# A change to a kernel

A Trainium2 kernel in Tile for eight cores. Each change is traced through the code before it is run; then its result is given, and at the end why.

## The inputs

From the reference program:

~~~python
kernel_name = 'mk_flamingo_gated_d1_seqx_r8_65349a'
~~~

The reference program's inputs, by name, type and shape, before any split over the cores:

~~~text
x: bfloat16 [32, 128, 128]
ctx_1024: bfloat16 [32, 128, 128]
mask_BxS2_ff0: bfloat16 [32, 128]
g_xattn: bfloat16 [1]
g_ffn: bfloat16 [1]
L0_xattn_wq: bfloat16 [128, 128]
L0_xattn_bq: bfloat16 [128]
L0_xattn_wk: bfloat16 [128, 128]
L0_xattn_bk: bfloat16 [128]
L0_xattn_wv: bfloat16 [128, 128]
L0_xattn_bv: bfloat16 [128]
L0_xattn_wo: bfloat16 [128, 128]
L0_xattn_bo: bfloat16 [128]
L0_ffn_gate_w: bfloat16 [128, 8]
L0_ffn_w1: bfloat16 [8, 128, 512]
L0_ffn_w3: bfloat16 [8, 128, 512]
L0_ffn_w2: bfloat16 [8, 512, 128]
~~~

## The kernel

This version passes the check below.

~~~python
import numpy as np
import ml_dtypes
import concourse.bass as bass
from concourse import mybir
from concourse.libnrt import PhysicalAddress, get_dma_mask_from_physical, logical_to_physical_core_id
AX = ("core_a", "core_b", "hbm")
BF = mybir.dt.bfloat16
F32 = mybir.dt.float32
U32 = mybir.dt.uint32
ALU = mybir.AluOpType
ACT = mybir.ActivationFunctionType
NB, S, D, H, DK, E, F = 4, 128, 128, 16, 8, 8, 512
NC = F // 128
def input_shard_spec():
    return {"x": (AX, None, None), "ctx_1024": (AX, None, None), "mask_BxS2_ff0": (AX, None)}
def send_mask(src, dst):
    full = get_dma_mask_from_physical(src, dst)
    engines = [i for i in range(16) if full >> i & 1]
    if len(engines) > 8:
        engines = engines[::2]
    return sum(1 << i for i in engines)
def constants():
    i = np.arange(128)
    window = (np.abs(i[:, None] - i[None, :]) <= 32) | (i[:, None] < 16) | (i[None, :] < 16)
    neg = np.where(window, 0.0, -30000.0)
    cb = np.concatenate([np.eye(128), neg], 1).astype(ml_dtypes.bfloat16)
    hm = ((i[:, None] // 8) % 4 == np.arange(4)[None, :]).astype(np.float32)
    io = np.tile(np.arange(8, dtype=np.float32), (128, 1))
    cf = np.concatenate([np.eye(128, dtype=np.float32), hm, io], 1).astype(np.float32)
    return cb, cf
def kernel(tc, ins, outs):
    nc = tc.nc
    out = outs[0]
    ov = out.rearrange("(r b) t d -> b t r d", b=NB)
    cb_np, cf_np = constants()
    cb_d, cf_d = nc.inline_tensor(cb_np, name="const_bf"), nc.inline_tensor(cf_np, name="const_f32")
    V, A, P, T, SP = nc.vector, nc.scalar, nc.gpsimd, nc.tensor, nc.sync
    with (
        tc.sbuf_pool(name="const", bufs=1) as cst,
        tc.sbuf_pool(name="keep", bufs=1) as keep,
        tc.sbuf_pool(name="work", bufs=3) as wk,
        tc.psum_pool(name="big", bufs=5) as pbig,
        tc.psum_pool(name="misc", bufs=3) as pmisc,
    ):
        X = cst.tile([128, NB, D], BF, name="X")
        C = cst.tile([128, NB, D], BF, name="C")
        CB = cst.tile([128, 256], BF, name="CB")
        CF = cst.tile([128, 140], F32, name="CF")
        WQ = cst.tile([128, 128], BF, name="WQ")
        WK = cst.tile([128, 128], BF, name="WK")
        WV = cst.tile([128, 128], BF, name="WV")
        WO = cst.tile([128, 128], BF, name="WO")
        GW = cst.tile([128, 8], BF, name="GW")
        MK = cst.tile([128, NB], BF, name="MK")
        BQ = cst.tile([128, 1], BF, name="BQ")
        BK = cst.tile([128, 1], BF, name="BK")
        BV = cst.tile([128, 1], BF, name="BV")
        BO = cst.tile([1, 128], BF, name="BO")
        GG = cst.tile([128, 2], BF, name="GG")
        W1 = cst.tile([128, E, F], BF, name="W1")
        W3 = cst.tile([128, E, F], BF, name="W3")
        W2 = cst.tile([128, E, NC, D], BF, name="W2")
        SP.dma_start(out=X[:], in_=ins["x"].rearrange("b t d -> t b d"))
        A.dma_start(out=CB[:], in_=cb_d[:])
        A.dma_start(out=C[:], in_=ins["ctx_1024"].rearrange("b t d -> t b d"))
        SP.dma_start(out=WK[:], in_=ins["L0_xattn_wk"][:])
        SP.dma_start(out=WQ[:], in_=ins["L0_xattn_wq"][:])
        P.dma_start(out=BK[:], in_=ins["L0_xattn_bk"][:].unsqueeze(1))
        P.dma_start(out=BQ[:], in_=ins["L0_xattn_bq"][:].unsqueeze(1))
        A.dma_start(out=WV[:], in_=ins["L0_xattn_wv"][:])
        P.dma_start(out=MK[:], in_=ins["mask_BxS2_ff0"].rearrange("b s -> s b"))
        SP.dma_start(out=CF[:], in_=cf_d[:])
        P.dma_start(out=GG[:, 0:1], in_=ins["g_xattn"][:].unsqueeze(0).broadcast_to([128, 1]))
        P.dma_start(out=GG[:, 1:2], in_=ins["g_ffn"][:].unsqueeze(0).broadcast_to([128, 1]))
        SP.dma_start(out=WO[:], in_=ins["L0_xattn_wo"][:])
        P.dma_start(out=BV[:], in_=ins["L0_xattn_bv"][:].unsqueeze(1))
        P.dma_start(out=BO[:], in_=ins["L0_xattn_bo"][:].unsqueeze(0))
        P.dma_start(out=GW[:], in_=ins["L0_ffn_gate_w"][:])
        for lo, hi in ((0, 2), (2, 8)):
            SP.dma_start(out=W1[:, lo:hi], in_=ins["L0_ffn_w1"][lo:hi].rearrange("e d f -> d e f"))
            SP.dma_start(out=W3[:, lo:hi], in_=ins["L0_ffn_w3"][lo:hi].rearrange("e d f -> d e f"))
            SP.dma_start(out=W2[:, lo:hi], in_=ins["L0_ffn_w2"][lo:hi].rearrange("e (p c) d -> p e c d", c=NC))
        IDB, NEG = CB[:, 0:128], CB[:, 128:256]
        IDF, HM, IOT = CF[:, 0:128], CF[:, 128:132], CF[:, 132:140]
        G = [keep.tile([128, 8, D], BF, name=f"G{b}") for b in range(NB)]
        HALF = cst.tile([128, 1], F32, name="HALF")
        P.memset(HALF[:], -0.5)
        ONES = cst.tile([1, 128], BF, name="ONES")
        P.memset(ONES[:], 1.0)
        for b in range(NB):
            P.memset(G[b][:], 0.0)
        TG = cst.tile([128, 2], F32, name="TG")
        EM = cst.tile([128, NB], F32, name="EM")
        A.activation(TG[:], GG[:], ACT.Tanh)
        A.activation(EM[:], MK[:], ACT.Exp)
        TGH = cst.tile([128, 1], F32, name="TGH")
        P.tensor_scalar(TGH[:], TG[:, 1:2], 0.5, None, ALU.mult)
        XT = cst.tile([128, NB, 128], BF, name="XT")
        CT = cst.tile([128, NB, 128], BF, name="CT")
        XN = cst.tile([128, NB, D], BF, name="XN")
        st = cst.tile([128, NB, 6], F32, name="st")
        mv = cst.tile([128, NB, 2], F32, name="mv")
        rs = cst.tile([128, NB], F32, name="rs")
        ct_ps = pmisc.tile([128, NB, 128], BF, name="ct_ps", tag="m")
        for b in range(NB):
            T.transpose(ct_ps[:, b], C[:, b], IDB)
        A.copy(CT[:], ct_ps[:])
        def rstd(dst, var):
            P.tensor_scalar(dst, var, 1e-5, None, ALU.add)
            P.tensor_tensor(dst, dst, HALF[:].broadcast_to(list(dst.shape)), ALU.pow)
        for b in range(NB):
            V.bn_stats(st[:, b], X[:, b])
            V.bn_aggr(mv[:, b], st[:, b])
        for h in range(2):
            rstd(rs[:, 2 * h:2 * h + 2], mv[:, 2 * h:2 * h + 2, 1])
        for h in range(2):
            xt_ps = pmisc.tile([128, 2, 128], BF, name="xt_ps", tag="m")
            for b in (2 * h, 2 * h + 1):
                V.tensor_scalar(XN[:, b], X[:, b], mv[:, b, 0:1], rs[:, b:b + 1], ALU.subtract, ALU.mult)
                T.transpose(xt_ps[:, b - 2 * h], XN[:, b], IDB)
            V.tensor_copy(XT[:, 2 * h:2 * h + 2], xt_ps[:])
        KT = cst.tile([128, NB, 128], BF, name="KT")
        QT = cst.tile([128, NB, 128], BF, name="QT")
        QX = cst.tile([128, NB, 4, 128], BF, name="QX")
        VX = cst.tile([128, NB, H, DK + 1], BF, name="VX")
        k_ps = pbig.tile([128, NB, 128], F32, name="k_ps", tag="b")
        T.matmul(k_ps[:], WK[:], CT[:], start=True, stop=True)
        A.activation(KT[:], k_ps[:], ACT.Identity, bias=BK[:])
        v_ps = pbig.tile([128, NB, 128], F32, name="v_ps", tag="b")
        for b in range(NB):
            T.matmul(v_ps[:, b], CT[:, b], WV[:], start=True, stop=True)
            V.tensor_scalar(VX[:, b, :, 0:DK], v_ps[:, b].rearrange("p (h k) -> p h k", h=H), EM[:, b:b + 1], None, ALU.mult)
        P.tensor_copy(VX[:, :, :, DK], EM[:].unsqueeze(2).broadcast_to([128, NB, H]))
        for h in range(2):
            hb = slice(2 * h, 2 * h + 2)
            q_ps = pbig.tile([128, 2, 128], F32, name="q_ps", tag="b")
            T.matmul(q_ps[:], WQ[:], XT[:, hb], start=True, stop=True)
            A.activation(QT[:, hb], q_ps[:], ACT.Identity, bias=BQ[:])
            for v in range(4):
                V.tensor_scalar(QX[:, hb, v], QT[:, hb], HM[:, v:v + 1], None, ALU.mult)
        X1 = cst.tile([128, NB, D], F32, name="X1")
        BVB = cst.tile([128, 128], BF, name="BVB")
        BR = cst.tile([128, 128], F32, name="BR")
        WOF = cst.tile([128, 128], F32, name="WOF")
        GWF = cst.tile([128, 8], F32, name="GWF")
        P.tensor_copy(WOF[:], WO[:])
        P.tensor_copy(GWF[:], GW[:])
        P.tensor_copy(BVB[:], BV[:].broadcast_to([128, 128]))
        b_ps = pmisc.tile([128, 128], F32, name="b_ps", tag="m")
        T.matmul(b_ps[:], BVB[:], WO[:], start=True, stop=False)
        T.matmul(b_ps[:], ONES[:], BO[:], start=False, stop=True)
        V.tensor_scalar(BR[:], b_ps[:], TG[:, 0:1], None, ALU.mult)
        P.tensor_tensor(X1[:], X[:], BR[:].unsqueeze(1).broadcast_to([128, NB, 128]), ALU.add)
        RD = cst.tile([128, NB, H], F32, name="RD")
        ACC = cst.tile([128, NB, D], F32, name="ACC")
        ACC2 = cst.tile([128, NB, D], F32, name="ACC2")
        NT = cst.tile([128, NB, 128], BF, name="NT")
        GWT = cst.tile([128, NB, E], F32, name="GWT")
        last_exp = None
        for b in range(NB):
            PT = wk.tile([128, 4, 4, 128], BF, name="PT")
            for g in range(4):
                s_ps = pbig.tile([128, 4, 128], F32, name="s_ps", tag="b")
                T.matmul(s_ps[:], IDB, NEG.unsqueeze(1).broadcast_to([128, 4, 128]), start=True, stop=False)
                rows = slice(32 * g, 32 * g + 32)
                T.matmul(s_ps[:], KT[rows, b], QX[rows, b], start=False, stop=True)
                last_exp = A.activation(PT[:, g], s_ps[:], ACT.Exp, scale=float(1.0 / np.sqrt(DK)))
            o_ps = pmisc.tile([128, H, DK + 1], F32, name="o_ps", tag="m")
            for h in range(H):
                T.matmul(o_ps[:, h], PT[:, h // 4, h % 4], VX[:, b, h], start=True, stop=True)
            V.reciprocal(RD[:, b], o_ps[:, :, DK])
            O = wk.tile([128, H, DK], F32, name="O")
            V.tensor_tensor(O[:], o_ps[:, :, 0:DK], RD[:, b].unsqueeze(2).broadcast_to([128, H, DK]), ALU.mult)
            ot_ps = pmisc.tile([128, 128], F32, name="ot_ps", tag="m")
            T.transpose(ot_ps[:], O[:].rearrange("p h k -> p (h k)"), IDF)
            OT = wk.tile([128, 128], F32, name="OT")
            V.tensor_copy(OT[:], ot_ps[:])
            w_ps = pmisc.tile([128, 128], F32, name="w_ps", tag="m")
            T.matmul(w_ps[:], OT[:], WOF[:], start=True, stop=True)
            V.scalar_tensor_tensor(ACC[:, b], w_ps[:], TG[:, 0:1], X1[:, b], ALU.mult, ALU.add)
            st2 = wk.tile([128, 6], F32, name="st2")
            mv2 = wk.tile([128, 2], F32, name="mv2")
            rs2 = wk.tile([128, 1], F32, name="rs2")
            V.bn_stats(st2[:], ACC[:, b])
            V.bn_aggr(mv2[:], st2[:])
            rstd(rs2[:], mv2[:, 1:2])
            N2 = wk.tile([128, 128], F32, name="N2")
            V.tensor_scalar(N2[:], ACC[:, b], mv2[:, 0:1], rs2[:], ALU.subtract, ALU.mult)
            n_ps = pmisc.tile([128, 128], F32, name="n_ps", tag="m")
            T.transpose(n_ps[:], N2[:], IDF)
            V.tensor_copy(NT[:, b], n_ps[:])
            NTF = wk.tile([128, 128], F32, name="NTF")
            A.copy(NTF[:], n_ps[:])
            l_ps = pmisc.tile([128, 8], F32, name="l_ps", tag="m")
            T.matmul(l_ps[:], NTF[:], GWF[:], start=True, stop=True)
            lg = wk.tile([128, 8], F32, name="lg")
            V.tensor_copy(lg[:], l_ps[:])
            top = wk.tile([128, 8], F32, name="top")
            V.max(top[:], lg[:])
            idx = wk.tile([128, 8], U32, name="idx")
            V.max_index(idx[:], top[:], lg[:])
            idf = wk.tile([128, 2], F32, name="idf")
            P.tensor_copy(idf[:], idx[:, 0:2])
            dl = wk.tile([128, 1], F32, name="dl")
            P.tensor_tensor(dl[:], top[:, 0:1], top[:, 1:2], ALU.subtract)
            th = wk.tile([128, 1], F32, name="th")
            A.activation(th[:], dl[:], ACT.Tanh, scale=0.5)
            ww = wk.tile([128, 2], F32, name="ww")
            P.tensor_scalar(ww[:, 0:1], th[:], 1.0, TGH[:], ALU.add, ALU.mult)
            P.tensor_tensor(ww[:, 1:2], TG[:, 1:2], ww[:, 0:1], ALU.subtract)
            g0 = wk.tile([128, 8], F32, name="g0")
            g1 = wk.tile([128, 8], F32, name="g1")
            P.tensor_scalar(g0[:], IOT, idf[:, 0:1], ww[:, 0:1], ALU.is_equal, ALU.mult)
            P.tensor_scalar(g1[:], IOT, idf[:, 1:2], ww[:, 1:2], ALU.is_equal, ALU.mult)
            P.tensor_tensor(GWT[:, b], g0[:], g1[:], ALU.add)
        R = cst.tile([128, NB, D], BF, name="R")
        with tc.collective(replica_groups=[list(range(8))], shared_outs=[g[:] for g in G], sems=NB) as cc:
            for b in range(NB):
                for e in range(E):
                    h1 = pbig.tile([128, NC, 128], F32, name="h1", tag="b")
                    h3 = pbig.tile([128, NC, 128], F32, name="h3", tag="b")
                    w1v = W1[:, e].rearrange("d (p c) -> d c p", c=NC)
                    w3v = W3[:, e].rearrange("d (p c) -> d c p", c=NC)
                    for c in range(NC):
                        T.matmul(h1[:, c], w1v[:, c], NT[:, b], start=True, stop=True)
                    for c in range(NC):
                        T.matmul(h3[:, c], w3v[:, c], NT[:, b], start=True, stop=True)
                    sl = wk.tile([128, NC, 128], BF, name="sl")
                    with tc.issue_after(last_exp.ins):
                        A.activation(sl[:], h1[:], ACT.Silu)
                    hh = wk.tile([128, NC, 128], BF, name="hh")
                    V.tensor_tensor(hh[:], h3[:], sl[:], ALU.mult)
                    y = pmisc.tile([128, 128], F32, name="y", tag="m")
                    for c in range(NC):
                        T.matmul(y[:], hh[:, c], W2[:, e, c], start=(c == 0), stop=(c == NC - 1))
                    if e % 2 == 0:
                        V.scalar_tensor_tensor(ACC[:, b], y[:], GWT[:, b, e:e + 1], ACC[:, b], ALU.mult, ALU.add)
                    else:
                        ya = wk.tile([128, 128], F32, name="ya")
                        dst = ACC2[:, b] if e == 1 else ya[:]
                        A.activation(dst, y[:], ACT.Copy, scale=GWT[:, b, e:e + 1])
                        if e > 1:
                            P.tensor_tensor(ACC2[:, b], ACC2[:, b], ya[:], ALU.add)
                V.tensor_tensor(R[:, b], ACC[:, b], ACC2[:, b], ALU.add)
                for arm in tc.SwitchCoreId([mybir.EngineType.Pool]):
                    rank = arm.logical % 8
                    if rank == 0:
                        cc.wait_entry_barrier(synchronizes=[G[b][:]])
                        P.tensor_copy(G[b][:, 0, :], R[:, b])
                        cc.wait_inc(cc.sems[b], 7 * 8, acquire=[G[b][:]])
                    else:
                        root = logical_to_physical_core_id(arm.logical - rank, arm.node_id_4, trn_type="TRN2")
                        pa = PhysicalAddress.from_phys(root, node_id=arm.node_id_4)
                        cc.remote_dma(G[b][:, rank, :], R[:, b], remote_sem=cc.sems[b], pid=pa.pnc,
                                      routing_id=pa.rid, dma_engine_mask=send_mask(arm.pa.phys, root))
                SP.dma_start(out=ov[b], in_=G[b][:])
~~~

## The check

Each version is built for the chip and then run in the instruction-level simulator with its race detector on. The run must end, and the outputs must be finite and agree with the reference within bounds. A version can fail by a data race, a semaphore race, a deadlock, NaN or inf, wrong values, a read of memory that it has not written, or a refusal by the build. The simulator fills memory that was never written with NaN and refuses most reads of bytes that still belong to an earlier tile. Tile gives a tile its slot at its first write; tiles of one tag take their slots in the order in which the code first writes them, while other ready work may be reordered; a deadlock over slots is found when the kernel is built. The race detector takes semaphore waits and drains, with what follows from them, as order. Queue order serves between TensorE's matmuls and transposes, except in the row-tile case below; on another engine it does not order a compute instruction's write after an earlier compute instruction's read, whatever the distance. It also counts as data races, when nothing orders them, two engines on one PSUM bank and 32-partition quadrant, reads included; two matmuls from different row tiles of one tiling mode into one bank and quadrant; and two Pool instructions in which different Q7 cores both read or both write the same 16 partitions, the cores being counted from each operand's start partition. A wait on an engine's compute instruction covers its earlier compute instructions. Most reads of SBUF or PSUM bytes last written under another tensor's name are refused, padding included.

## Change 1, to the kernel above

~~~diff
--- before.py
+++ after.py
@@ -22,8 +22,8 @@
 def constants():
     i = np.arange(128)
     window = (np.abs(i[:, None] - i[None, :]) <= 32) | (i[:, None] < 16) | (i[None, :] < 16)
-    neg = np.where(window, 0.0, -30000.0)
-    cb = np.concatenate([np.eye(128), neg], 1).astype(ml_dtypes.bfloat16)
+    keep = window.astype(np.float32)
+    cb = np.concatenate([np.eye(128), keep], 1).astype(ml_dtypes.bfloat16)
     hm = ((i[:, None] // 8) % 4 == np.arange(4)[None, :]).astype(np.float32)
     io = np.tile(np.arange(8, dtype=np.float32), (128, 1))
     cf = np.concatenate([np.eye(128, dtype=np.float32), hm, io], 1).astype(np.float32)
@@ -37,182 +37,169 @@
     V, A, P, T, SP = nc.vector, nc.scalar, nc.gpsimd, nc.tensor, nc.sync
     with (
         tc.sbuf_pool(name="const", bufs=1) as cst,
-        tc.sbuf_pool(name="keep", bufs=1) as keep,
         tc.sbuf_pool(name="work", bufs=3) as wk,
         tc.psum_pool(name="big", bufs=5) as pbig,
         tc.psum_pool(name="misc", bufs=3) as pmisc,
     ):
-        X = cst.tile([128, NB, D], BF, name="X")
-        C = cst.tile([128, NB, D], BF, name="C")
-        CB = cst.tile([128, 256], BF, name="CB")
-        CF = cst.tile([128, 140], F32, name="CF")
-        WQ = cst.tile([128, 128], BF, name="WQ")
-        WK = cst.tile([128, 128], BF, name="WK")
-        WV = cst.tile([128, 128], BF, name="WV")
-        WO = cst.tile([128, 128], BF, name="WO")
-        GW = cst.tile([128, 8], BF, name="GW")
-        MK = cst.tile([128, NB], BF, name="MK")
-        BQ = cst.tile([128, 1], BF, name="BQ")
-        BK = cst.tile([128, 1], BF, name="BK")
-        BV = cst.tile([128, 1], BF, name="BV")
-        BO = cst.tile([1, 128], BF, name="BO")
-        GG = cst.tile([128, 2], BF, name="GG")
-        W1 = cst.tile([128, E, F], BF, name="W1")
-        W3 = cst.tile([128, E, F], BF, name="W3")
-        W2 = cst.tile([128, E, NC, D], BF, name="W2")
-        SP.dma_start(out=X[:], in_=ins["x"].rearrange("b t d -> t b d"))
-        A.dma_start(out=CB[:], in_=cb_d[:])
+        def sb(shape, dt, name):
+            return cst.tile(shape, dt, name=name)
+        X = [sb([128, 2, D], BF, f"X{h}") for h in range(2)]
+        C = sb([128, NB, D], BF, "C")
+        CB, CF = sb([128, 256], BF, "CB"), sb([128, 140], F32, "CF")
+        WQ, WK, WV, WO = (sb([128, 128], BF, n) for n in ("WQ", "WK", "WV", "WO"))
+        GW, MK = sb([128, 8], BF, "GW"), sb([128, NB], BF, "MK")
+        BQ, BK, BV = (sb([128, 1], BF, n) for n in ("BQ", "BK", "BV"))
+        BO, GG = sb([1, 128], BF, "BO"), sb([128, 2], BF, "GG")
+        W1, W3 = sb([128, E, F], BF, "W1"), sb([128, E, F], BF, "W3")
+        W2 = sb([128, E, NC, D], BF, "W2")
+        xv = ins["x"].rearrange("b t d -> t b d")
+        SP.dma_start(out=X[0][:], in_=xv[:, 0:2])
         A.dma_start(out=C[:], in_=ins["ctx_1024"].rearrange("b t d -> t b d"))
-        SP.dma_start(out=WK[:], in_=ins["L0_xattn_wk"][:])
+        SP.dma_start(out=CB[:], in_=cb_d[:])
+        A.dma_start(out=WK[:], in_=ins["L0_xattn_wk"][:])
+        P.dma_start(out=BK[:], in_=ins["L0_xattn_bk"][:].unsqueeze(1))
+        SP.dma_start(out=X[1][:], in_=xv[:, 2:4])
+        A.dma_start(out=WV[:], in_=ins["L0_xattn_wv"][:])
         SP.dma_start(out=WQ[:], in_=ins["L0_xattn_wq"][:])
-        P.dma_start(out=BK[:], in_=ins["L0_xattn_bk"][:].unsqueeze(1))
-        P.dma_start(out=BQ[:], in_=ins["L0_xattn_bq"][:].unsqueeze(1))
-        A.dma_start(out=WV[:], in_=ins["L0_xattn_wv"][:])
         P.dma_start(out=MK[:], in_=ins["mask_BxS2_ff0"].rearrange("b s -> s b"))
+        SP.dma_start(out=BQ[:], in_=ins["L0_xattn_bq"][:].unsqueeze(1))
         SP.dma_start(out=CF[:], in_=cf_d[:])
         P.dma_start(out=GG[:, 0:1], in_=ins["g_xattn"][:].unsqueeze(0).broadcast_to([128, 1]))
         P.dma_start(out=GG[:, 1:2], in_=ins["g_ffn"][:].unsqueeze(0).broadcast_to([128, 1]))
         SP.dma_start(out=WO[:], in_=ins["L0_xattn_wo"][:])
-        P.dma_start(out=BV[:], in_=ins["L0_xattn_bv"][:].unsqueeze(1))
-        P.dma_start(out=BO[:], in_=ins["L0_xattn_bo"][:].unsqueeze(0))
-        P.dma_start(out=GW[:], in_=ins["L0_ffn_gate_w"][:])
+        SP.dma_start(out=BV[:], in_=ins["L0_xattn_bv"][:].unsqueeze(1))
+        SP.dma_start(out=BO[:], in_=ins["L0_xattn_bo"][:].unsqueeze(0))
+        SP.dma_start(out=GW[:], in_=ins["L0_ffn_gate_w"][:])
         for lo, hi in ((0, 2), (2, 8)):
             SP.dma_start(out=W1[:, lo:hi], in_=ins["L0_ffn_w1"][lo:hi].rearrange("e d f -> d e f"))
             SP.dma_start(out=W3[:, lo:hi], in_=ins["L0_ffn_w3"][lo:hi].rearrange("e d f -> d e f"))
             SP.dma_start(out=W2[:, lo:hi], in_=ins["L0_ffn_w2"][lo:hi].rearrange("e (p c) d -> p e c d", c=NC))
-        IDB, NEG = CB[:, 0:128], CB[:, 128:256]
+        IDB, WM = CB[:, 0:128], CB[:, 128:256]
         IDF, HM, IOT = CF[:, 0:128], CF[:, 128:132], CF[:, 132:140]
-        G = [keep.tile([128, 8, D], BF, name=f"G{b}") for b in range(NB)]
-        HALF = cst.tile([128, 1], F32, name="HALF")
-        P.memset(HALF[:], -0.5)
-        ONES = cst.tile([1, 128], BF, name="ONES")
-        P.memset(ONES[:], 1.0)
-        for b in range(NB):
-            P.memset(G[b][:], 0.0)
-        TG = cst.tile([128, 2], F32, name="TG")
-        EM = cst.tile([128, NB], F32, name="EM")
-        A.activation(TG[:], GG[:], ACT.Tanh)
-        A.activation(EM[:], MK[:], ACT.Exp)
-        TGH = cst.tile([128, 1], F32, name="TGH")
-        P.tensor_scalar(TGH[:], TG[:, 1:2], 0.5, None, ALU.mult)
-        XT = cst.tile([128, NB, 128], BF, name="XT")
-        CT = cst.tile([128, NB, 128], BF, name="CT")
-        XN = cst.tile([128, NB, D], BF, name="XN")
-        st = cst.tile([128, NB, 6], F32, name="st")
-        mv = cst.tile([128, NB, 2], F32, name="mv")
-        rs = cst.tile([128, NB], F32, name="rs")
+        HALF, ONES, warm = sb([128, 2], F32, "HALF"), sb([1, 128], BF, "ONES"), sb([128, 2], F32, "warm")
+        V.memset(HALF[:], -0.5)
+        V.memset(ONES[:], 1.0)
+        A.activation(warm[:], HALF[:], ACT.Exp)
+        CT, XT = sb([128, NB, 128], BF, "CT"), sb([128, NB, 128], BF, "XT")
+        KT, QT = sb([128, NB, 128], BF, "KT"), sb([128, NB, 128], BF, "QT")
+        QX, VX = sb([128, NB, 4, 128], BF, "QX"), sb([128, NB, H, DK + 1], BF, "VX")
+        XN = sb([128, NB, D], BF, "XN")
+        st, mv, rs = sb([128, NB, 6], F32, "st"), sb([128, NB, 2], F32, "mv"), sb([128, NB], F32, "rs")
+        TG, EM, TGH = sb([128, 2], F32, "TG"), sb([128, NB], F32, "EM"), sb([128, 1], F32, "TGH")
+        def rstd(dst, var):
+            P.tensor_scalar(dst, var, 1e-5, None, ALU.add)
+            P.tensor_tensor(dst, dst, HALF[:, 0:dst.shape[1]], ALU.pow)
+        for h in range(2):
+            for b in (2 * h, 2 * h + 1):
+                V.bn_stats(st[:, b], X[h][:, b - 2 * h])
+                V.bn_aggr(mv[:, b], st[:, b])
+            rstd(rs[:, 2 * h:2 * h + 2], mv[:, 2 * h:2 * h + 2, 1])
         ct_ps = pmisc.tile([128, NB, 128], BF, name="ct_ps", tag="m")
         for b in range(NB):
             T.transpose(ct_ps[:, b], C[:, b], IDB)
         A.copy(CT[:], ct_ps[:])
-        def rstd(dst, var):
-            P.tensor_scalar(dst, var, 1e-5, None, ALU.add)
-            P.tensor_tensor(dst, dst, HALF[:].broadcast_to(list(dst.shape)), ALU.pow)
-        for b in range(NB):
-            V.bn_stats(st[:, b], X[:, b])
-            V.bn_aggr(mv[:, b], st[:, b])
-        for h in range(2):
-            rstd(rs[:, 2 * h:2 * h + 2], mv[:, 2 * h:2 * h + 2, 1])
-        for h in range(2):
-            xt_ps = pmisc.tile([128, 2, 128], BF, name="xt_ps", tag="m")
-            for b in (2 * h, 2 * h + 1):
-                V.tensor_scalar(XN[:, b], X[:, b], mv[:, b, 0:1], rs[:, b:b + 1], ALU.subtract, ALU.mult)
-                T.transpose(xt_ps[:, b - 2 * h], XN[:, b], IDB)
-            V.tensor_copy(XT[:, 2 * h:2 * h + 2], xt_ps[:])
-        KT = cst.tile([128, NB, 128], BF, name="KT")
-        QT = cst.tile([128, NB, 128], BF, name="QT")
-        QX = cst.tile([128, NB, 4, 128], BF, name="QX")
-        VX = cst.tile([128, NB, H, DK + 1], BF, name="VX")
         k_ps = pbig.tile([128, NB, 128], F32, name="k_ps", tag="b")
         T.matmul(k_ps[:], WK[:], CT[:], start=True, stop=True)
         A.activation(KT[:], k_ps[:], ACT.Identity, bias=BK[:])
-        v_ps = pbig.tile([128, NB, 128], F32, name="v_ps", tag="b")
-        for b in range(NB):
-            T.matmul(v_ps[:, b], CT[:, b], WV[:], start=True, stop=True)
-            V.tensor_scalar(VX[:, b, :, 0:DK], v_ps[:, b].rearrange("p (h k) -> p h k", h=H), EM[:, b:b + 1], None, ALU.mult)
-        P.tensor_copy(VX[:, :, :, DK], EM[:].unsqueeze(2).broadcast_to([128, NB, H]))
         for h in range(2):
             hb = slice(2 * h, 2 * h + 2)
+            xt_ps = pmisc.tile([128, 2, 128], BF, name="xt_ps", tag="m")
+            for b in (2 * h, 2 * h + 1):
+                V.tensor_scalar(XN[:, b], X[h][:, b - 2 * h], mv[:, b, 0:1], rs[:, b:b + 1], ALU.subtract, ALU.mult)
+                T.transpose(xt_ps[:, b - 2 * h], XN[:, b], IDB)
+            V.tensor_copy(XT[:, hb], xt_ps[:])
             q_ps = pbig.tile([128, 2, 128], F32, name="q_ps", tag="b")
             T.matmul(q_ps[:], WQ[:], XT[:, hb], start=True, stop=True)
             A.activation(QT[:, hb], q_ps[:], ACT.Identity, bias=BQ[:])
             for v in range(4):
                 V.tensor_scalar(QX[:, hb, v], QT[:, hb], HM[:, v:v + 1], None, ALU.mult)
-        X1 = cst.tile([128, NB, D], F32, name="X1")
-        BVB = cst.tile([128, 128], BF, name="BVB")
-        BR = cst.tile([128, 128], F32, name="BR")
-        WOF = cst.tile([128, 128], F32, name="WOF")
-        GWF = cst.tile([128, 8], F32, name="GWF")
-        P.tensor_copy(WOF[:], WO[:])
-        P.tensor_copy(GWF[:], GW[:])
-        P.tensor_copy(BVB[:], BV[:].broadcast_to([128, 128]))
-        b_ps = pmisc.tile([128, 128], F32, name="b_ps", tag="m")
-        T.matmul(b_ps[:], BVB[:], WO[:], start=True, stop=False)
-        T.matmul(b_ps[:], ONES[:], BO[:], start=False, stop=True)
-        V.tensor_scalar(BR[:], b_ps[:], TG[:, 0:1], None, ALU.mult)
-        P.tensor_tensor(X1[:], X[:], BR[:].unsqueeze(1).broadcast_to([128, NB, 128]), ALU.add)
-        RD = cst.tile([128, NB, H], F32, name="RD")
-        ACC = cst.tile([128, NB, D], F32, name="ACC")
-        ACC2 = cst.tile([128, NB, D], F32, name="ACC2")
-        NT = cst.tile([128, NB, 128], BF, name="NT")
-        GWT = cst.tile([128, NB, E], F32, name="GWT")
+        A.activation(EM[:], MK[:], ACT.Exp)
+        v_ps = pbig.tile([128, NB, 128], F32, name="v_ps", tag="b")
+        for b in range(NB):
+            T.matmul(v_ps[:, b], CT[:, b], WV[:], start=True, stop=True)
+        for b in range(NB):
+            V.tensor_scalar(VX[:, b, :, 0:DK], v_ps[:, b].rearrange("p (h k) -> p h k", h=H), EM[:, b:b + 1], None, ALU.mult)
+        P.tensor_copy(VX[:, :, :, DK], EM[:].unsqueeze(2).broadcast_to([128, NB, H]))
+        X1, BVB = sb([128, NB, D], F32, "XRES"), sb([128, 128], BF, "BVB")
+        BR, WOF, GWF = sb([128, 128], F32, "BR"), sb([128, 128], F32, "WOF"), sb([128, 8], F32, "GWF")
+        def residual():
+            A.activation(TG[:], GG[:], ACT.Tanh)
+            P.tensor_scalar(TGH[:], TG[:, 1:2], 0.5, None, ALU.mult)
+            P.tensor_copy(BVB[:], BV[:].broadcast_to([128, 128]))
+            P.tensor_copy(WOF[:], WO[:])
+            P.tensor_copy(GWF[:], GW[:])
+            b_ps = pmisc.tile([128, 128], F32, name="b_ps", tag="m")
+            T.matmul(b_ps[:], BVB[:], WO[:], start=True, stop=False)
+            T.matmul(b_ps[:], ONES[:], BO[:], start=False, stop=True)
+            V.tensor_scalar(BR[:], b_ps[:], TG[:, 0:1], None, ALU.mult)
+            for h in range(2):
+                P.tensor_tensor(X1[:, 2 * h:2 * h + 2], X[h][:], BR[:].unsqueeze(1).broadcast_to([128, 2, 128]), ALU.add)
+        RD = sb([128, NB, H], F32, "RD")
+        ACC, ACC2 = sb([128, NB, D], F32, "ACC"), sb([128, NB, D], F32, "ACC2")
+        NT, GWT = sb([128, NB, 128], BF, "NT"), sb([128, NB, E], F32, "GWT")
+        PT = {}
         last_exp = None
-        for b in range(NB):
-            PT = wk.tile([128, 4, 4, 128], BF, name="PT")
+        def scores(b):
+            nonlocal last_exp
+            PT[b] = wk.tile([128, 4, 4, 128], BF, name="PT")
             for g in range(4):
                 s_ps = pbig.tile([128, 4, 128], F32, name="s_ps", tag="b")
-                T.matmul(s_ps[:], IDB, NEG.unsqueeze(1).broadcast_to([128, 4, 128]), start=True, stop=False)
                 rows = slice(32 * g, 32 * g + 32)
-                T.matmul(s_ps[:], KT[rows, b], QX[rows, b], start=False, stop=True)
-                last_exp = A.activation(PT[:, g], s_ps[:], ACT.Exp, scale=float(1.0 / np.sqrt(DK)))
-            o_ps = pmisc.tile([128, H, DK + 1], F32, name="o_ps", tag="m")
+                T.matmul(s_ps[:], KT[rows, b], QX[rows, b], start=True, stop=True)
+                last_exp = A.activation(PT[b][:, g], s_ps[:], ACT.Exp, scale=float(1.0 / np.sqrt(DK)))
+                V.tensor_tensor(PT[b][:, g], PT[b][:, g], WM.unsqueeze(1).broadcast_to([128, 4, 128]), ALU.mult)
+        def attend(b):
+            fp = pmisc.tile([128, 512], F32, name="fp", tag="m")
+            o_ps = fp[:, 0:144].rearrange("p (h k) -> p h k", h=H)
+            ot_ps, w_ps, n_ps, l_ps = fp[:, 144:272], fp[:, 272:400], fp[:, 0:128], fp[:, 400:408]
             for h in range(H):
-                T.matmul(o_ps[:, h], PT[:, h // 4, h % 4], VX[:, b, h], start=True, stop=True)
+                T.matmul(o_ps[:, h], PT[b][:, h // 4, h % 4], VX[:, b, h], start=True, stop=True)
             V.reciprocal(RD[:, b], o_ps[:, :, DK])
             O = wk.tile([128, H, DK], F32, name="O")
             V.tensor_tensor(O[:], o_ps[:, :, 0:DK], RD[:, b].unsqueeze(2).broadcast_to([128, H, DK]), ALU.mult)
-            ot_ps = pmisc.tile([128, 128], F32, name="ot_ps", tag="m")
-            T.transpose(ot_ps[:], O[:].rearrange("p h k -> p (h k)"), IDF)
+            T.transpose(ot_ps, O[:].rearrange("p h k -> p (h k)"), IDF)
             OT = wk.tile([128, 128], F32, name="OT")
-            V.tensor_copy(OT[:], ot_ps[:])
-            w_ps = pmisc.tile([128, 128], F32, name="w_ps", tag="m")
-            T.matmul(w_ps[:], OT[:], WOF[:], start=True, stop=True)
-            V.scalar_tensor_tensor(ACC[:, b], w_ps[:], TG[:, 0:1], X1[:, b], ALU.mult, ALU.add)
-            st2 = wk.tile([128, 6], F32, name="st2")
-            mv2 = wk.tile([128, 2], F32, name="mv2")
-            rs2 = wk.tile([128, 1], F32, name="rs2")
+            V.tensor_copy(OT[:], ot_ps)
+            T.matmul(w_ps, OT[:], WOF[:], start=True, stop=True)
+            V.scalar_tensor_tensor(ACC[:, b], w_ps, TG[:, 0:1], X1[:, b], ALU.mult, ALU.add)
+            st2, mv2, rs2 = (wk.tile([128, n], F32, name=f"ln{n}") for n in (6, 2, 1))
             V.bn_stats(st2[:], ACC[:, b])
             V.bn_aggr(mv2[:], st2[:])
             rstd(rs2[:], mv2[:, 1:2])
             N2 = wk.tile([128, 128], F32, name="N2")
             V.tensor_scalar(N2[:], ACC[:, b], mv2[:, 0:1], rs2[:], ALU.subtract, ALU.mult)
-            n_ps = pmisc.tile([128, 128], F32, name="n_ps", tag="m")
-            T.transpose(n_ps[:], N2[:], IDF)
-            V.tensor_copy(NT[:, b], n_ps[:])
+            T.transpose(n_ps, N2[:], IDF)
+            V.tensor_copy(NT[:, b], n_ps)
             NTF = wk.tile([128, 128], F32, name="NTF")
-            A.copy(NTF[:], n_ps[:])
-            l_ps = pmisc.tile([128, 8], F32, name="l_ps", tag="m")
-            T.matmul(l_ps[:], NTF[:], GWF[:], start=True, stop=True)
-            lg = wk.tile([128, 8], F32, name="lg")
-            V.tensor_copy(lg[:], l_ps[:])
-            top = wk.tile([128, 8], F32, name="top")
+            V.tensor_copy(NTF[:], n_ps)
+            T.matmul(l_ps, NTF[:], GWF[:], start=True, stop=True)
+            lg, top = wk.tile([128, 8], F32, name="lg"), wk.tile([128, 8], F32, name="top")
+            idx, idf = wk.tile([128, 8], U32, name="idx"), wk.tile([128, 2], F32, name="idf")
+            V.tensor_copy(lg[:], l_ps)
             V.max(top[:], lg[:])
-            idx = wk.tile([128, 8], U32, name="idx")
             V.max_index(idx[:], top[:], lg[:])
-            idf = wk.tile([128, 2], F32, name="idf")
             P.tensor_copy(idf[:], idx[:, 0:2])
-            dl = wk.tile([128, 1], F32, name="dl")
+            dl, th, ww = (wk.tile([128, n], F32, name=nm) for n, nm in ((1, "dl"), (1, "th"), (2, "ww")))
             P.tensor_tensor(dl[:], top[:, 0:1], top[:, 1:2], ALU.subtract)
-            th = wk.tile([128, 1], F32, name="th")
             A.activation(th[:], dl[:], ACT.Tanh, scale=0.5)
-            ww = wk.tile([128, 2], F32, name="ww")
             P.tensor_scalar(ww[:, 0:1], th[:], 1.0, TGH[:], ALU.add, ALU.mult)
             P.tensor_tensor(ww[:, 1:2], TG[:, 1:2], ww[:, 0:1], ALU.subtract)
-            g0 = wk.tile([128, 8], F32, name="g0")
-            g1 = wk.tile([128, 8], F32, name="g1")
+            g0, g1 = wk.tile([128, 8], F32, name="g0"), wk.tile([128, 8], F32, name="g1")
             P.tensor_scalar(g0[:], IOT, idf[:, 0:1], ww[:, 0:1], ALU.is_equal, ALU.mult)
             P.tensor_scalar(g1[:], IOT, idf[:, 1:2], ww[:, 1:2], ALU.is_equal, ALU.mult)
             P.tensor_tensor(GWT[:, b], g0[:], g1[:], ALU.add)
+        scores(0)
+        residual()
+        scores(1)
+        attend(0)
+        scores(2)
+        attend(1)
+        scores(3)
+        attend(2)
+        attend(3)
+        G = [sb([128, 8, D], BF, f"G{b}") for b in range(NB)]
+        for b in range(NB):
+            P.memset(G[b][:], 0.0)
         R = cst.tile([128, NB, D], BF, name="R")
         with tc.collective(replica_groups=[list(range(8))], shared_outs=[g[:] for g in G], sems=NB) as cc:
             for b in range(NB):
~~~

### Trace

1. Hunks in order.
 - `constants`: the additive mask becomes a 0/1 `keep`, in the same columns of `CB`.
 - Pools: `keep` goes. All constants are made through `sb(...)` in `cst`.
 - Loads: `X` becomes tiles `X0` and `X1` of [128,2,128]. Several loads move between the SP, A and P queues.
 - Set-up: `HALF` becomes [128,2]; the memsets move to V; a `warm` activation is added. Layer norm, Q and V projections are reordered on tags "m" and "b".
 - Residual terms move into `residual()`.
 - `scores(b)`: the mask matmul goes; a V multiply by `WM` follows the exp.
 - `attend(b)`: five PSUM tiles become slices of one `fp` bank.
 - The call order interleaves the batches; `G` and its memsets come after `attend(3)`. The collective is unchanged.

2. Names. The list `X` makes `X0` and `X1`; the variable `X1` is made as `"XRES"`, so it has its own tile in a one-slot pool. `CT`, `KT`, `RD` and the others each appear once. `G{b}` has four names, hence four tiles, live together as before. `ln6`, `ln2` and `ln1` are distinct tags in `wk`. No slot is shared by accident.

3. Space. The weights stay at 8 KiB each for `W1`, `W3` and `W2`; `G` is four times 2 KiB, moved and not added. Growth is a few bytes for `HALF` and `warm`. PSUM stays at 5 + 3 = 8 banks, and `fp` is 512 fp32 = 2048 bytes, exactly one bank.

4. First reads. `HALF[:]` is set by `V.memset` before `warm` and `rstd` read it. `rstd` takes `HALF[:, 0:dst.shape[1]]`: dst [128,2] gives two columns, `rs2` [128,1] gives one. `ONES` is written on V and read in `residual()`. `TG` and `TGH` are written in `residual()`, called before `attend(0)` uses them. `X1` is filled for h=0 (batches 0,1) and h=1 (batches 2,3). `WOF` and `GWF` are written there too. Every moved read has an earlier writer under the same name.

5. Loads. `xv[:, 0:2]` and `xv[:, 2:4]` match the [128,2,128] tiles. The vectors moved to SP involve no cast (BF to BF), no accumulate and no transpose, so HWDGE is legal for them; 128 short runs are far below 65,535 descriptors. Tile generates the completion semaphores, so moving queues drops no wait.

6. Projections. Tag "b" is first written as `k_ps`, `q_ps` (h=0), `q_ps` (h=1), `v_ps`, then the `s_ps` tiles. The fifth tile is the first `s_ps`; the sixth takes the slot of `k_ps`, released by the `KT` activation. `ct_ps`, two `xt_ps` and `b_ps` on "m" need the fourth to wait for the `A.copy` of `CT`, which needs nothing later. `V.tensor_scalar` on `v_ps` needs `EM`, which needs only `MK`. No cycle arises.

7. Scores. Can removing the full-array matmul leave a bank unset? `T.matmul(s_ps[:], KT[rows, b], QX[rows, b], start=True, stop=True)` has K=32 but writes all 128 output partitions and 512 columns, with `start=True`, so it overwrites everything. Each `g` is a different row tile, and two row tiles on one bank would be a conflict. Each `g` takes its own `s_ps`, and a slot returns only after the exp has read it, which itself follows the matmul. The wait through A orders the two row tiles.

8. Mask values. `exp(s + (-30000)*scale)` was 0 outside the window; now `exp(s)` is multiplied by 0. Inside it is multiplied by 1, exact in bf16. `s_ps` is [key, v, query] and `window` is symmetric, so its orientation does not matter. Denominators come from column `DK` of `VX` through the masked `PT`, so they shrink too. Could an unmasked exp overflow, giving inf times 0? bf16 has the range of fp32, and with normalized queries and 8-wide heads scaled by 1/√8 a score near 88 would be needed. The input scale is not printed, but scores inside the window go through the same exp unmasked, so ordinary inputs stay far below that.

9. The new V op: `PT[b][:, g]` in place with `WM.unsqueeze(1).broadcast_to([128, 4, 128])`. Both SBUF inputs start at partition 0, so no quadrant mismatch exists. The in-place overlap is element for element, and `tensor_tensor` has no 2-port mode. Exp on A to V to the `o_ps` matmuls is a RAW chain that Tile turns into semaphores.

10. `PT` slots. With `bufs=3`, `PT[0]`, `PT[1]`, `PT[2]` take three slots; `PT[3]` needs `PT[0]` back, which its matmuls in `attend(0)` release. `attend(0)` comes before `scores(3)` in code, and those matmuls need `VX`, `PT[0]` and a slot of tag "m" for `fp`. No slot deadlock.

11. The `fp` bank. Slices: o 0:144, ot 144:272, w 272:400, n 0:128 (over o), l 400:408. Does a `start=True` destroy a partial sum? The Trainium skill's PSUM page says the first matmul clears the written bits over the whole bank but not the data. Every matmul here is a complete group, so none is open when another starts; the 16 heads are each one matmul. Do PE and V meet on the bank? The transpose to ot needs `O`, V's last read of o; the w matmul needs `OT`; n needs `N2`, after the w read and, through it, the o reads; l needs `NTF`, read after `NT`. Every PE write follows the last V read through data, and Tile also orders same-bank pairs of two engines. `NTF` moving from A to V removes one more reader from the bank.

12. "m" slots: `b_ps`, `fp` 0 to 3, then `y`. The fourth `fp` waits for the first one's `lg` copy, and nothing in that chain needs a later tile. `th` on A waits for `dl` on Pool and, through it, for `top` on V.

13. `last_exp` through `nonlocal` is now the last exp of `scores(3)`. Silu is held behind it, and that exp depends on `attend(0)`'s release of `PT`, not on any Silu. No cycle.

14. `G`. Before, the memsets came early; now they come just before the collective. Could a remote write meet a later memset? `shared_outs=[g[:] for g in G]` and `wait_entry_barrier(synchronizes=[G[b][:]])` follow the memsets in code, so the barrier's dependencies on `G` include them. The inside of the collective is not changed. Rank 0's copy also follows, and other ranks still store zeros.

15. Pool ops all start at partition 0 on both operands, so no two cores touch one another's 16 partitions; none touches PSUM.

16. Weighing: no fault was found. The riskiest new access is the reuse of columns 0:128 of `fp` for n over o, closed by `T.transpose(n_ps, N2[:], IDF)` depending on `N2`, which follows V's reads of o. The late `G` memset comes second, closed by `shared_outs=[g[:] for g in G]` as far as the printed lines show. The forecast is that the version passes.

Verdict before the run: it passes the check (chance of passing: 85 in 100).

### Result

The version passed the check.

## Why change 1 passed

A near version deadlocked:

~~~text
concourse.bass_interp.DeadlockException: Deadlock detected!
Tile X1_225 (needed by I-261, InstTensorTensor from kernel.py::136) is waiting for a slot of tag 'X1' (without tag= or offset=, a tile's tag is its name) of pool 'const' (bufs=1); all of that tag's slots are held by X1_107.
Tile fp_491 (needed by I-492, InstMatmult from kernel.py::156) is waiting for a slot of tag 'm' of pool 'misc' (bufs=3); all of that tag's slots are held by fp_280, fp_356, fp_432.
If the tiles on a line above must be live at the same time, raise bufs= for their tag or give some of them another tag.
[cut]
~~~

From that version to this one:

~~~diff
--- before.py
+++ after.py
@@ -121,5 +121,5 @@
             V.tensor_scalar(VX[:, b, :, 0:DK], v_ps[:, b].rearrange("p (h k) -> p h k", h=H), EM[:, b:b + 1], None, ALU.mult)
         P.tensor_copy(VX[:, :, :, DK], EM[:].unsqueeze(2).broadcast_to([128, NB, H]))
-        X1, BVB = sb([128, NB, D], F32, "X1"), sb([128, 128], BF, "BVB")
+        X1, BVB = sb([128, NB, D], F32, "XRES"), sb([128, 128], BF, "BVB")
         BR, WOF, GWF = sb([128, 128], F32, "BR"), sb([128, 128], F32, "WOF"), sb([128, 8], F32, "GWF")
         def residual():
~~~

By default a tile's tag is its name; the near version's message says so. `X = [sb([128, 2, D], BF, f"X{h}") for h in range(2)]` already takes the tags `X0` and `X1`, and `cst` has `bufs=1`. The residual tile is held in the variable `X1` but made under the name `"XRES"`, so it gets a slot of its own.

In the near version it was named `"X1"`. Its first write is `P.tensor_tensor(X1[:, 2 * h:2 * h + 2], X[h][:], ...)`, which is I-261: counted on from the hunk header above, that statement stands on line 136, the line that the message gives. Over its two trips that loop also reads `X[1]`, the only other tile of that name and so X1_107, the holder of the only slot. The slot cannot be freed until the h=1 trip has read it, and both trips write the new tile, so neither can start until it is freed: a cycle.

The second line of the message follows from the first. `V.scalar_tensor_tensor(ACC[:, b], w_ps, TG[:, 0:1], X1[:, b], ...)` waits for the residual, so the banks of fp_280, fp_356 and fp_432 are not released, and fp_491, the fourth, finds no slot among three. The single changed name removes both waits; `bufs=3` on `misc` is then enough, since each `fp` ends with the `lg` copy.

On a chip. No chip run of this version is shown, and a pass in the simulator leaves that open.

The trace in hindsight. Step 2 decided it: "the variable `X1` is made as `"XRES"`, so it has its own tile in a one-slot pool". That is exactly the line the near version lacked. Step 12's slot order, `b_ps` and then four `fp` tiles in three slots, fits the message, where the fourth `fp` waits on three held ones. Step 8's bound on unmasked scores was a guess about inputs not printed; the run settles it for the drawn inputs only. Step 14: the run found no fault in the late memsets of `G`.

To carry over. When tiles made in a loop get formatted names, compare every generated name with the other names in that pool: where the tag is the name and has one slot (`bufs=1`), a tile written by an instruction that itself reads its namesake waits for ever.
